# Two gated cross-attention layers, a quantised projection and routed experts

A Trainium2 kernel in raw Bass, and a series of changes to it. Each change is traced through the code, then its result is given.

The kernel runs two cross-attention layers over 2048 tokens and 1601 context rows, then a gated expert mixture, with explicit semaphores on five engines. For each block of 512 queries the tensor engine scores chunks of keys into `MBANK`, and the vector engine reduces them to row maxima one block ahead of their use. Scores go through `SBANK`, the scalar engine exponentiates them into the ring `PB`, and `weigh` accumulates the products with the values in `OBANK`. Denominators, the turned maxima and the output projection share `EBANK`, and `add_heads` adds the gated result into `X`. Counts such as `mx_scored`, `mx_reduced`, `exp_done`, `pv_done`, `p_added` and `x_added` order every reuse of a bank or slot.

## The inputs

The reference program's inputs, by name, type and shape:

~~~text
x: float32 [1, 2048, 256]
ctx_1024: float32 [1, 1601, 256]
g_xattn: float32 [2]
g_ffn: float32 [2]
L0_xattn_Wq: float32 [256, 256]
L0_xattn_bq: float32 [256]
L0_xattn_Wkv: float32 [256, 512]
L0_xattn_bkv: float32 [512]
L0_xattn_Wo: float32 [256, 256]
L0_xattn_bo: float32 [256]
L0_ffn_weight: float32 [256, 256]
L0_ffn_bias: float32 [256]
L1_xattn_w_q: float32 [256, 1024]
L1_xattn_w_k: float32 [256, 1024]
L1_xattn_w_v: float32 [256, 1024]
L1_xattn_w_o: float32 [1024, 256]
L1_ffn_router_w: float32 [8, 256]
L1_ffn_w1: float32 [8, 256, 512]
L1_ffn_w2: float32 [8, 512, 256]
~~~

## The kernel

This version passes the check below. Parts that the changes do not touch are left out, as marked.

~~~python
from contextlib import ExitStack
import concourse.bass as bass
from concourse import mybir
from concourse.alu_op_type import AluOpType as ALU
F32, F16, BF16, U32 = mybir.dt.float32, mybir.dt.float16, mybir.dt.bfloat16, mybir.dt.uint32
I32 = mybir.dt.int32
ACT = mybir.ActivationFunctionType
AX = mybir.AxisListType
T = 2048
E = 256
C = 1601
H = 16
P = 128
NT = T // P
NB = T // 512
KT = -(-C // P)
KLAST = C - (KT - 1) * P
KC = E // P
NEXP = 8
FF = 512
EPS = 1e-5
REL = C - T
TAB0 = (KT - 1) * P - REL
TABW = TAB0 + C - REL + 8 & ~7
WINW = C + 3 * P
CHUNKS = [(0, 401), (401, 400), (801, 400), (1201, 400)]
NCH = len(CHUNKS)
SMALL = 9 * 16
PR = 13
PIECES = [(0, 6), (6, KT - 1), (KT - 1, KT)]
LAG = 3
ROOT_HALF = 0.70710678
class Layer:
    def __init__(self, n, group, dim, scale):
        self.n = n
        self.group = group
        self.dim = dim
        self.scale = scale
        self.groups = H // group
        self.iters = self.groups * NB
        self.units = KT * group
        self.slot = P // group
        self.chunks = group * 4 * NCH
        self.chunk_units = self.units - (8 if n == 0 else 6)
        self.turn_at = self.units - (6 if n == 0 else 4)
        self.den_at = 8 if n == 0 else 4
        self.wo_at = 26 if n == 0 else 18
        self.loads = 16 * (12 if n == 0 else 7)
        self.adds = (KT - 2) * group
def keys(t):
    return P if t < KT - 1 else KLAST
def flamingo_gated_two_layer_kernel(nc, x, ctx, g_xattn, g_ffn, wq0, bq0, wkv0, bkv0, wo0, bo0, fw, fb,
                                    wq1, wk1, wv1, wo1, router, w1, w2, out):
    L0 = Layer(0, 4, 16, 16 ** -0.5)
    L1 = Layer(1, 2, 64, 64 ** -0.5)
    es = ExitStack()
    with es:
        def sb(name, shape, dt):
            return es.enter_context(nc.sbuf_tensor(name, shape, dt))
        def sem(name):
            return es.enter_context(nc.semaphore(name))
        X = sb("X", [P, NT, E], F32)
        XT = sb("XT", [P, KC, T], F32)
        CT = sb("CT", [P, KC, C + 7], F32)
        KS = sb("KS", [P, 2, 4, KT * P], F16)
        QS = sb("QS", [P, 2, 4, T], F16)
        QM = sb("QM", [P, 2, 4, T], BF16)
        PB = sb("PB", [P, PR, 512], F32)
        WOG = sb("WOG", [P, 2, E], F32)
        TAB = sb("TAB", [P, 3, TABW], F16)
        OO = sb("OO", [P, 2, 512], F32)
        ACC = sb("ACC", [P, 2, 512], F32)
        IDF = sb("IDF", [P, P], F32)
        IDH = sb("IDH", [P, 10, P], F16)
        SEL = sb("SEL", [P, P], F32)
        ONES = sb("ONES", [P, P], F32)
        WQ = sb("WQ", [P, 2, KC, P], F32)
        WK = sb("WK", [P, 2, KC, P], F32)
        MX = sb("MX", [P, 4, 4, NCH], F32)
        MN = sb("MN", [P, 4, 4], F32)
        MS = sb("MS", [P, 4, P], F16)
        SLOPE4 = sb("SLOPE4", [P, H], F32)
        STAT = sb("STAT", [P, NT, 6], F32)
        MV = sb("MV", [P, NT, 2], F32)
        VE = sb("VE", [P, NT], F32)
        SD = sb("SD", [P, NT], F32)
        RS = sb("RS", [P, NT], F32)
        NW = sb("NW", [P, NT], F32)
        GATE = sb("GATE", [P, 4], F32)
        GRAW = sb("GRAW", [P, 4], F32)
        BQ = sb("BQ", [P, KC, 2], F32)
        BK = sb("BK", [P, KC], F32)
        QSC = sb("QSC", [P, KC], F32)
        ROWS = sb("ROWS", [1, 3 * E], F32)
        RT = sb("RT", [P, KC, NEXP], F32)
        TW = sb("TW", [P, 4, NT], F32)
        IOT = sb("IOT", [P, NEXP], F32)
        BANK = [es.enter_context(nc.psum_tensor(f"bank{i}", [P, 512], F32)) for i in range(8)]
        XTf = XT[:, :, :].rearrange("p k t -> p (k t)")
        VG = XTf[:, 0:KT * P].rearrange("p (t c) -> p t c", c=P)
        WIN = XTf[:, KT * P:KT * P + (WINW + 1) // 2].bitcast(F16)
        REC = XTf[:, 3400:3912]
        JUNK = [XTf[:, 2900 + 204 * i:3104 + 204 * i].bitcast(BF16) for i in range(2)]
        Y = PB[:, 0:8, :].rearrange("p a c -> p (a c)").rearrange("p (i e) -> p i e", e=E)
        VST = PB[:, 8:12, :].rearrange("p a c -> p (a c)").rearrange("p (s c) -> p s c", s=2)
        QMf = QM[:, :, :, :].rearrange("p a b c -> p (a b c)")
        CX = QMf.bitcast(F32)[:, 0:KT * E].rearrange("p (i e) -> p i e", e=E)
        STG = QMf.bitcast(F16).rearrange("p (s n c) -> p s n c", s=2, n=4)
        QZ = [QMf.bitcast(F32)[:, i * NT * E:(i + 1) * NT * E].rearrange("p (i e) -> p i e", e=E) for i in range(2)]
        STM = [OO[:, :, :].rearrange("p a c -> p (a c)").bitcast(BF16),
               ACC[:, :, :].rearrange("p a c -> p (a c)").bitcast(BF16)]
        KSf = KS[:, :, :, :].rearrange("p a b c -> p (a b c)").bitcast(F32)
        QSf = QS[:, :, :, :].rearrange("p a b c -> p (a b c)").bitcast(F32)
        FW = KSf[:, 0:KC * E].rearrange("p (i e) -> p i e", e=E)
        FZ = [KSf[:, (1 + i) * KC * E:(2 + i) * KC * E].rearrange("p (i e) -> p i e", e=E) for i in range(2)]
        FWT = KSf[:, 3 * KC * E:4 * KC * E].rearrange("p (k o) -> p k o", k=KC)
        W1S = [KSf[:, i * 1024:(i + 1) * 1024].rearrange("p (k f) -> p k f", k=KC) for i in range(2)]
        W2S = [KSf[:, (2 + i) * 1024:(3 + i) * 1024].rearrange("p (k f) -> p k f", k=4) for i in range(2)]
        HT = [QSf[:, i * 2048:(i + 1) * 2048].rearrange("p (f t) -> p f t", f=4) for i in range(2)]
        WV = QSf[:, 0:KC * 1024].rearrange("p (k f) -> p k f", k=KC)
        TABf = TAB[:, :, :].rearrange("p a c -> p (a c)").bitcast(F32)
        wide = lambda i: TABf[:, i * NT * NEXP:(i + 1) * NT * NEXP].rearrange("p (i e) -> p i e", e=NEXP)
        LG, TOP, TIX = wide(0), wide(1), wide(2).bitcast(U32)
        HOT = [wide(3), wide(4)]
        BS = [wide(5), wide(6)]
        GE = TABf[:, 7 * NT * NEXP:8 * NT * NEXP].rearrange("p (e i) -> p e i", i=NT)
        def scratch(name, shape, dt):
            return nc.dram_tensor(name, shape, dt, kind="Internal").ap()
        QH_D = [scratch("qh0", (E, T), F16), scratch("qh1", (1024, T), F16)]
        QL_D = [scratch("ql0", (E, T), F16), scratch("ql1", (1024, T), F16)]
        QM_D = scratch("qm0", (E, T), BF16)
        KH_D = [scratch("kh0", (E, C), F16), scratch("kh1", (1024, C), F16)]
        KL_D = [scratch("kl0", (E, C), F16), scratch("kl1", (1024, C), F16)]
        V_D = [scratch("v0", (KT * P, 512), F32), scratch("v1", (KT * P, 1024), F32)]
        MBANK = BANK[0:2]
        SBANK = BANK[2:5]
        OBANK = BANK[5]
        EBANK = BANK[6:8]
        x_loaded, ctx_loaded, small_loaded = sem("x_loaded"), sem("ctx_loaded"), sem("small_loaded")
        consts = sem("consts")
        tables = sem("tables")
        gates = sem("gates")
        dve_chain = sem("dve_chain")
        pool_chain = sem("pool_chain")
        stats = sem("stats")
# ... lines 146 to 194 left out
        def split(n):
            return n // 4, n % 4, (n // 4) % 2
        def ge(eng, s, n, per, off):
            if isinstance(n, int) and n * per + off <= 0:
                return
            eng.wait_ge(s, n * per + off)
        block = es.enter_context(nc.Block())
        @block.sync
        def _(sp):
            def load(dst, src, s):
                sp.dma_start(dst, src).then_inc(s, 16)
            load(CX[:, 0:KT - 1, :], ctx[0, 0:(KT - 1) * P, :].rearrange("(i p) e -> p i e", p=P), ctx_loaded)
            load(CX[0:KLAST, KT - 1, :], ctx[0, (KT - 1) * P:C, :], ctx_loaded)
            load(X[:, :, :], x[0].rearrange("(i p) e -> p i e", p=P), x_loaded)
            def proj_weights(l, m, par, cols):
                wq, wk = (wq0, wkv0) if l == 0 else (wq1, wk1)
                load(WQ[:, par, :, :], wq.rearrange("(k p) n -> p k n", p=P)[:, :, cols], w_loaded[l][par])
                load(WK[:, par, :, :], wk.rearrange("(k p) n -> p k n", p=P)[:, :, cols], w_loaded[l][par])
            def store_slice(l, m, par, rows):
                for s in (hi_done[l], lo_done[l]):
                    ge(sp, s, m, 8, 8)
                for d, n, w in ((QH_D, 0, T), (QL_D, 1, T), (KH_D, 2, C), (KL_D, 3, C)):
                    sp.dma_start(d[l][rows, :], STG[:, par, n, 0:w]).then_inc(st_out[l][par], 16)
            def store_values(l, n, par):
                kr = keys(n)
                ge(sp, v_evac[l], n, 1 + l, 1 + l)
                w = 512 if l == 0 else 1024
                sp.dma_start(V_D[l][n * P:n * P + kr, :], VST[0:kr, par, 0:w]).then_inc(v_out[l][par], 16)
            def load_stacks(l, g, par):
                L = (L0, L1)[l]
# ... lines 225 to 252 left out
            def load_values(l, g):
                L = (L0, L1)[l]
                for i, (t0, t1) in enumerate(PIECES):
                    if not (isinstance(g, int) and g == 0):
                        sp.wait_ge(pv_done[l], (g * NB - 1) * L.units + t1 * L.group)
                        sp.sem_inc(sp_passed, 1)
                    if t1 < KT:
                        v = V_D[l][t0 * P:t1 * P, :].rearrange("(t p) n -> p t n", p=P)
                        load(VG[:, t0:t1, :], v[:, :, bass.ds(g * P, P)], vg_ld[l][i])
                    else:
                        load(VG[0:KLAST, KT - 1, :], V_D[l][t0 * P:C, bass.ds(g * P, P)], vg_ld[l][i])
            def attention_loads(l):
                L = (L0, L1)[l]
# ... lines 266 to 268 left out
                def next_group(g, par):
                    load_values(l, g - 1)
                    sp.wait_ge(wo_done[l], 2 * NB * (g - 1))
                    sp.sem_inc(sp_passed, 1)
                    load_stacks(l, g, par)
# ... lines 274 to 290 left out
            attention_loads(0)
            sp.wait_ge(pv_done[0], L0.iters * L0.units)
            load(FW[:, :, :], fw.rearrange("(i p) e -> p i e", p=P), fw_loaded)
            load(WV[:, :, :], wv1.rearrange("(k p) n -> p k n", p=P), wv_loaded[1])
# ... lines 295 to 312 left out
            def expert(e, par):
                load(W1S[par], w1[e].rearrange("(k p) f -> p k f", p=P) if isinstance(e, int)
                     else w1[bass.ds(e, 1)].rearrange("o (k p) f -> p (o k) f", p=P), w1_ld[par])
                load(W2S[par], w2[e].rearrange("(k p) f -> p k f", p=P) if isinstance(e, int)
                     else w2[bass.ds(e, 1)].rearrange("o (k p) f -> p (o k) f", p=P), w1_ld[par])
# ... lines 318 to 327 left out
        def _(pool):
            links = [0]
            def plink(ins):
                links[0] += 1
                ins.then_inc(pool_chain, 1)
                pool.wait_ge(pool_chain, links[0])
            plink(nc.gpsimd.memset(IDF[:, :], 0.0))
# ... lines 335 to 344 left out
            nc.gpsimd.iota(IOT[:, :], pattern=[[1, NEXP]], base=0, channel_multiplier=0,
                           allow_small_or_imprecise_dtypes=True).then_inc(consts, 1)
            for k in range(KC):
                inv = lambda j: 2.0 ** ((8 * k + j + 1) / 2) / 4
# ... lines 349 to 353 left out
            nc.gpsimd.iota(KSf[:, 0:TABW], pattern=[[1, TABW]], base=-TAB0, channel_multiplier=-1,
                           allow_small_or_imprecise_dtypes=True).then_inc(consts, 1)
            pool.wait_ge(tables, 3)
            nc.gpsimd.memset(KSf[:, :], 0.0).then_inc(cleared, 1)
# ... lines 358 to 363 left out
            nc.gpsimd.memset(KS[64:65, :, :, :], 1.0).then_inc(cleared, 1)
            def window(nt):
                qb = nt % 4
                if not (isinstance(nt, int) and nt == 0):
                    pool.wait_ge(mx_reduced[0], nt * L0.chunks)
                at = (3 - qb) * 256 + (TAB0 - REL - 3 * P - 3 * 512) // 2
                nc.gpsimd.tensor_copy(WIN[:, :].bitcast(I32), TAB[:, 0, :].bitcast(I32)[:, bass.ds(at, (WINW + 1) // 2)]
                                      ).then_inc(win_ready, 1)
# ... lines 372 to 382 left out
            def sums(n):
                for t in range(2, KT):
                    kr = keys(t)
                    for h in range(2):
                        u = 2 * t + h
                        pool.wait_ge(exp_done[1], L1.units * n + u + 1)
                        if t == 2:
                            pool.wait_ge(acc_begun, 2 * n + h + 1)
                        else:
                            pool.wait_ge(p_added, L1.adds * n + 2 * (t - 3) + h + 1)
                        nc.gpsimd.tensor_tensor(out=ACC[0:kr, h, :], in0=ACC[0:kr, h, :], in1=PB[0:kr, u % PR, :],
                                                op=ALU.add).then_inc(p_added, 1)
            sums(0)
            with pool.Fori(1, L1.iters) as n:
                sums(n)
        @block.scalar
        def _(act):
            def load(dst, src):
                act.dma_start(dst, src).then_inc(small_loaded, 16)
            load(GRAW[:, 0:2], g_xattn.rearrange("(a n) -> a n", a=1).broadcast_to([P, 2]))
            load(GRAW[:, 2:4], g_ffn.rearrange("(a n) -> a n", a=1).broadcast_to([P, 2]))
# ... lines 404 to 406 left out
            with nc.allow_non_contiguous_dma(reason="small"):
                load(BQ[:, :, 0], bq0.rearrange("(k p) -> p k", p=P))
                load(BK[:, :], bkv0[0:E].rearrange("(k p) -> p k", p=P))
                for k in range(KC):
                    load(RT[:, k, :], router.rearrange("e (k p) -> k p e", p=P)[k])
            act.wait_ge(small_loaded, SMALL)
            nc.scalar.activation(GATE[:, :], GRAW[:, :], ACT.Tanh).then_inc(gates, 1)
            def take_transposes(stage, dst, n, even):
                for j in range(n):
                    if (j % 2 == 0) == even:
                        act.wait_ge(tp_done[stage], j + 1)
                        d, w = dst(j)
                        nc.scalar.activation(d, BANK[j % 4][:, 0:w], ACT.Copy).then_inc(tp_evac_a[stage], 1)
            def ctx_dst(j):
                k, b = j & 1, j >> 1
                w = min(512, C - 512 * b)
                return CT[:, k, 512 * b:512 * b + w], w
            def xt_dst(j):
                k, b = j & 1, j >> 1
                return XT[:, k, 512 * b:512 * b + 512], 512
            def root(stage):
                act.wait_ge(var_ready, stage + 1)
                nc.scalar.activation(SD[:, :], VE[:, :], ACT.Sqrt).then_inc(sd_ready, 1)
            def take_values(l):
                w = E if l == 0 else 512
                for n in range(KT):
                    kr, par = keys(n), n & 1
                    if n >= 2:
                        act.wait_ge(v_out[l][par], 16 * (n // 2))
                    for j in range(1 + l):
                        b = (1 + l) * n + j
                        act.wait_ge(pv_proj[l], b + 1)
                        src = BANK[b % 8][0:kr, 0:w]
                        if l == 0:
                            nc.scalar.activation(VST[0:kr, par, 0:512].rearrange("p (h c) -> p h c", c=32)[:, :, 0:16],
                                                 src.rearrange("p (h c) -> p h c", c=16), ACT.Copy).then_inc(v_evac[l], 1)
                        else:
                            nc.scalar.activation(VST[0:kr, par, 512 * j:512 * j + 512], src, ACT.Copy).then_inc(v_evac[l], 1)
            def high_parts(l, m, par):
                for j in range(8):
                    act.wait_ge(pj_done[l], 8 * m + j + 1)
                    b = j & 3
                    w = 512 if j < 4 else min(512, C - 512 * b)
                    dst = STG[:, par, 0 if j < 4 else 2, 512 * b:512 * b + w]
                    if l == 0:
                        bias = BQ[:, m, 0:1] if j < 4 else BK[:, m:m + 1]
                        nc.scalar.activation(dst, BANK[j][:, 0:w], ACT.Identity, bias=bias).then_inc(hi_done[l], 1)
                        if j < 4:
                            nc.scalar.activation(STM[m][:, 512 * b:512 * b + 512], BANK[j][:, :], ACT.Identity,
                                                 bias=BQ[:, m, 1:2], scale=QSC[:, m:m + 1]).then_inc(qm_done, 1)
                    else:
                        nc.scalar.activation(dst, BANK[j][:, 0:w], ACT.Copy).then_inc(hi_done[l], 1)
            def m_rows(l, nt):
                L = (L0, L1)[l]
                g, qb, par = split(nt)
                act.wait_ge(m_turned[l], nt + 1)
                for h in range(L.group):
                    slot = h if l == 0 else 2 * h + 1
                    nc.scalar.activation(QS[64:65, par, slot, bass.ds(qb * 512, 512)],
                                         EBANK[1][32 * h:32 * h + 1, :], ACT.Copy).then_inc(m_row[l], 1)
            def attend(l, n, last):
                L = (L0, L1)[l]
                first = isinstance(n, int) and n == 0
                for u in range(L.units):
                    if u == LAG and not first:
                        take_output(l, n - 1)
                    t, h = divmod(u, L.group)
                    kr = keys(t)
                    act.wait_ge(scored[l], L.units * n + u + 1)
                    if not (first and u < PR):
                        act.wait_ge(pv_done[l], L.units * n + u - PR + 1)
                        if l == 1:
                            pt, ph = divmod(u - PR if u >= PR else u - PR + L.units, 2)
                            back = 0 if u >= PR else 1
                            if pt < 2:
                                act.wait_ge(acc_begun, 2 * n + ph + 1 - 2 * back)
                            else:
                                act.wait_ge(p_added, L.adds * n + 2 * (pt - 2) + ph + 1 - L.adds * back)
                    nc.scalar.activation(PB[0:kr, u % PR, :], SBANK[u % 3][0:kr, :], ACT.Exp,
                                         scale=L.scale).then_inc(exp_done[l], 1)
                    if u == L.turn_at + 1 and not last:
                        m_rows(l, n + 1)
            def take_output(l, e):
                act.wait_ge(pv_done[l], (L0, L1)[l].units * (e + 1))
                ge(act, on_done[l], e, 1, 0)
                nc.scalar.activation(OO[:, 0, :], OBANK[:, :], ACT.Copy).then_inc(osb_done[l], 1)
            def attention(l):
                L = (L0, L1)[l]
                m_rows(l, 0)
                attend(l, 0, False)
                with act.Fori(1, L.iters - 1) as n:
                    attend(l, n, False)
                attend(l, L.iters - 1, True)
                take_output(l, L.iters - 1)
            take_transposes(ctx_t, ctx_dst, 8, True)
            root(0)
            take_transposes(0, xt_dst, 8, True)
            act.wait_ge(vst_const, 1)
            take_values(0)
            act.wait_ge(biases, 1)
            for m in range(KC):
                high_parts(0, m, m)
            attention(0)
# ... lines 510 to 516 left out
            with act.Fori(1, 4) as k:
                for par in range(2):
                    act.wait_ge(st_out[1][par], 64 * k)
                    high_parts(1, 2 * k + par, par)
            attention(1)
            root(3)
            take_transposes(3, xt_dst, 8, True)
            act.wait_ge(e_in, 1)
            nc.scalar.activation(TW[:, 1, :], TW[:, 0, :], ACT.Exp).then_inc(e_out, 1)
            def gelus(e):
                for b in range(4):
                    for f in range(4):
                        i = 4 * b + f
                        act.wait_ge(h_mm, e * 16 + i + 1)
                        if f == 0:
                            ge(act, mo_done, e * 4 + b, 2, -2)
                        nc.scalar.activation(HT[b & 1][:, f, :], BANK[i % 4][:, :], ACT.Gelu).then_inc(h_act, 1)
            gelus(0)
            with act.Fori(1, NEXP) as e:
                gelus(e)
        @block.vector
        def _(dve):
            chain = [0]
            def link(ins):
                chain[0] += 1
                ins.then_inc(dve_chain, 1)
                dve.wait_ge(dve_chain, chain[0])
            def normalise(stage):
# ... lines 545 to 560 left out
            def take_transposes(stage, n, dst):
                for j in range(1, n, 2):
                    dve.wait_ge(tp_done[stage], j + 1)
                    d, w = dst(j)
                    nc.vector.tensor_copy(d, BANK[j % 4][:, 0:w]).then_inc(tp_evac_v[stage], 1)
            def ctx_dst(j):
                k, b = j & 1, j >> 1
                w = min(512, C - 512 * b)
                return CT[:, k, 512 * b:512 * b + w], w
            def xt_dst(j):
                k, b = j & 1, j >> 1
                return XT[:, k, 512 * b:512 * b + 512], 512
            def quantise(src, z0, z1, nt, done):
                n = nt * 8
                s, r = BS[0][:, 0:nt, :], BS[1][:, 0:nt, :]
# ... lines 576 to 587 left out
                link(nc.vector.tensor_tensor(flat(z0), flat(z0), flat(z1), ALU.subtract))
                nc.vector.tensor_tensor(blocks(src), blocks(z0), per(s), ALU.mult).then_inc(done, 1)
            dve.wait_ge(consts, 7)
            for m in range(9):
# ... lines 592 to 608 left out
            def low_parts(l, m, par):
                for j in range(8):
# ... lines 611 to 619 left out
                                                       scalar=BQ[:, m, 0:1] if j < 4 else BK[:, m:m + 1], in1=hi,
                                                       op0=ALU.add, op1=ALU.subtract).then_inc(lo_done[l], 1)
                    else:
                        nc.vector.tensor_tensor(lo, BANK[j][:, 0:w], hi, ALU.subtract).then_inc(lo_done[l], 1)
            def chunk_max(l, nt, c):
                L = (L0, L1)[l]
                h, i, ch = c >> 4, (c >> 2) & 3, c & 3
                k0, w = CHUNKS[ch]
                dve.wait_ge(mx_scored[l], L.chunks * nt + c + 1)
                src = MBANK[c & 1][:, 0:w]
                if l == 0:
                    if c == 0:
                        dve.wait_ge(win_ready, nt + 1)
                    dve.sem_inc(dve_passed, 1)
                    at = (3 - i) * P + k0
                    ins = nc.vector.tensor_tensor_reduce(out=JUNK[c & 1][:, 0:w], in0=src, in1=WIN[:, at:at + w], scale=1.0,
                                                         scalar=-3e38, op0=ALU.add, op1=ALU.max,
                                                         accum_out=MX[:, h, i, ch:ch + 1])
                else:
                    ins = nc.vector.tensor_reduce(MX[:, h, i, ch:ch + 1], src, axis=AX.X, op=ALU.max)
                ins.then_inc(mx_reduced[l], 1)
            def negate_max(l, nt):
                L = (L0, L1)[l]
                g, qb, par = split(nt)
                dve.wait_ge(mx_reduced[l], L.chunks * (nt + 1))
                ge(dve, m_turned[l], nt, 1, 0)
                cols = MS[:, :, 0:32 * L.group:32].rearrange("p i h -> p h i")
                mx = MX[:, 0:L.group, :, :]
                if l == 0:
                    nc.vector.tensor_reduce(MN[:, :, :], mx, axis=AX.X, op=ALU.max, negate=True).then_inc(mn_ready, 1)
                    dve.wait_ge(mn_ready, nt + 1)
                    s4 = SLOPE4[:, bass.ds(4 * g, 4)].unsqueeze(2).broadcast_to([P, 4, 4])
                    nc.vector.tensor_tensor(cols, MN[:, :, :], s4, ALU.mult).then_inc(m_neg[l], 1)
                else:
                    nc.vector.tensor_reduce(cols, mx, axis=AX.X, op=ALU.max, negate=True).then_inc(m_neg[l], 1)
            def reciprocal_piece(l, e, i):
                if i == 0:
                    dve.wait_ge(den_done[l], e + 1)
                at = slice(P * i, P * i + P)
                nc.vector.reciprocal(REC[:, at], EBANK[0][:, at]).then_inc(rec_done[l], 1)
            def divide(l, e):
                dve.wait_ge(rec_done[l], 4 * (e + 1))
                dve.wait_ge(osb_done[l], e + 1)
                nc.vector.tensor_tensor(OO[:, 1, :], OO[:, 0, :], REC[:, :], ALU.mult).then_inc(on_done[l], 1)
            def add_heads(l, e, j):
                g, qb, par = split(e)
                dve.wait_ge(wo_done[l], 2 * e + j + 1)
                ge(dve, x_added[l], e, 2, j)
                xs = X[:, :, :].rearrange("p i e -> p (i e)")[:, bass.ds(qb * 1024 + 512 * j, 512)]
                nc.vector.scalar_tensor_tensor(out=xs, in0=EBANK[j][:, :], scalar=GATE[:, l:l + 1], in1=xs,
                                               op0=ALU.mult, op1=ALU.add).then_inc(x_added[l], 1)
            def finish(l, e):
                for i in range(4):
                    reciprocal_piece(l, e, i)
                divide(l, e)
                for j in range(2):
                    add_heads(l, e, j)
            def begin_sum(n, h):
                dve.wait_ge(exp_done[1], L1.units * n + 3 + h)
                if h == 0:
                    ge(dve, den_done[1], n, 1, 0)
                nc.vector.tensor_tensor(ACC[:, h, :], PB[:, h, :], PB[:, 2 + h, :], ALU.add).then_inc(acc_begun, 1)
            def step(l, n, first, last):
                L = (L0, L1)[l]
                den, wo = L.den_at, L.wo_at
                for c in range(L.chunks):
                    if l == 1 and c in (den + 1, den + 2):
                        begin_sum(n, c - den - 1)
                    if not last:
                        chunk_max(l, n + 1, c)
                    if not first:
                        if c in range(den, den + 12, 3):
                            reciprocal_piece(l, n - 1, (c - den) // 3)
                        if c == den + 11:
                            divide(l, n - 1)
                        if c in (wo, wo + 1):
                            add_heads(l, n - 1, c - wo)
                if not last:
                    negate_max(l, n + 1)
            def attention(l):
                L = (L0, L1)[l]
                for c in range(L.chunks):
                    chunk_max(l, 0, c)
                negate_max(l, 0)
                step(l, 0, True, False)
                with dve.Fori(1, L.iters - 1) as n:
                    step(l, n, False, False)
                step(l, L.iters - 1, False, True)
                finish(l, L.iters - 1)
# ... lines 709 to 723 left out
            quantise(FW, FZ[0], FZ[1], KC, fw_q)
            dve.wait_ge(x_added[0], 2 * L0.iters)
            normalise(1)
            dve.wait_ge(y_ready[1], NT)
            quantise(Y, QZ[0], QZ[1], NT, xd_ready)
            dve.wait_ge(fwt_done, 1)
            nc.vector.tensor_copy(FWT.rearrange("p k o -> p (k o)"), BANK[4][:, :]).then_inc(fwt_evac, 1)
            take_transposes(1, 8, xt_dst)
            for j in range(NT // 2):
# ... lines 733 to 743 left out
            attention(1)
            dve.wait_ge(x_added[1], 2 * L1.iters)
            normalise(3)
            take_transposes(3, 8, xt_dst)
            dve.wait_ge(lg_done, 1)
            link(nc.vector.tensor_copy(LG[:, :, :].rearrange("p i e -> p (i e)"), BANK[4][:, 0:NT * NEXP]))
            for i in range(NT):
                nc.vector.max(TOP[:, i, :], LG[:, i, :]).then_inc(top_done, 1)
            dve.wait_ge(top_done, NT)
            for i in range(NT):
# ... lines 754 to 770 left out
            def combine(e):
                for b in range(4):
                    for i in range(4):
# ... lines 774 to 781 left out
                        if i % 2:
                            ins.then_inc(mo_added, 1)
            combine(0)
            with dve.Fori(1, NEXP) as e:
                combine(e)
        @block.tensor
        def _(pe):
            mm = nc.tensor.matmul
            def turn(stage, n, fill, first):
                for j in range(n):
                    if j >= 4:
                        pe.wait_ge((tp_evac_a, tp_evac_v)[j % 2][stage], j // 2 - 1)
                    fill(j, BANK[j % 4]).then_inc(tp_done[stage], 1)
            def ctx_bank(j, bank):
                k, b = j & 1, j >> 1
                for i in range(4 * b, min(4 * b + 4, KT)):
                    kr = keys(i)
                    last = nc.tensor.transpose(bank[:, (i & 3) * P:(i & 3) * P + kr], CX[0:kr, i, k * P:k * P + P],
                                               IDF[0:kr, 0:kr])
                return last
            def token_bank(ready):
                def fill(j, bank):
                    k, b = j & 1, j >> 1
                    pe.wait_ge(ready, min(4 * b + 4, ready_all.get(id(ready), NT)))
                    for i in range(4):
                        last = nc.tensor.transpose(bank[:, i * P:i * P + P], Y[:, 4 * b + i, k * P:k * P + P], IDF[:, :])
                    return last
                return fill
            ready_all = {id(xd_ready): 1}
            def turned(stage):
                pe.wait_ge(tp_evac_a[stage], 4)
                pe.wait_ge(tp_evac_v[stage], 4)
# ... lines 814 to 840 left out
                                  start=k == 0, stop=k == KC - 1)
                    last.then_inc(pj_done[l], 1)
            def chunk(l, nt, c):
                L = (L0, L1)[l]
                g, qb, par = split(nt)
                h, i, ch = c >> 4, (c >> 2) & 3, c & 3
                k0, w = CHUNKS[ch]
                if c == 0:
                    pe.wait_ge(stack_ld[l], L.loads * (g + 1))
                ge(pe, mx_reduced[l], nt, L.chunks, c - 1)
                at = bass.ds(qb * 512 + P * i, P)
                lhs, rhs = (QM[:, par, h, at], KS[:, par, h, k0:k0 + w]) if l == 0 else \
                    (QS[:, par, 2 * h, at], KS[:, par, 2 * h, k0:k0 + w])
                mm(MBANK[c & 1][:, 0:w], lhs, rhs, start=True, stop=True).then_inc(mx_scored[l], 1)
            def turn_maxima(l, nt):
                pe.wait_ge(m_neg[l], nt + 1)
                ge(pe, x_added[l], nt - 1, 2, 0)
                for i in range(4):
                    last = mm(EBANK[1][:, P * i:P * i + P], MS[:, i, :], IDH[:, 9, :], start=True, stop=True)
                last.then_inc(m_turned[l], 1)
            def score(l, n, u):
                L = (L0, L1)[l]
                g, qb, par = split(n)
                t, h = divmod(u, L.group)
                kr = keys(t)
                ge(pe, exp_done[l], n, L.units, max(u - 2, 0))
                if u == 0:
                    pe.wait_ge(m_row[l], L.group * (n + 1))
                o = SBANK[u % 3][0:kr, :]
                kt, qs = slice(t * P, t * P + kr), bass.ds(qb * 512, 512)
                if l == 0:
                    mm(o, KS[:, par, h, kt], QS[:, par, h, qs], start=True, stop=False)
                    m = 2 * g + (h + 1) // 2
                    at = bass.ds(qb * 512 + TAB0 + REL - t * P, 512)
                    for half in ((0,) if h & 1 else (1, 2)):
                        last = mm(o, IDH[:, m, 0:kr], TAB[:, half, at], start=False, stop=half != 1)
                else:
                    mm(o, KS[:, par, 2 * h, kt], QS[:, par, 2 * h, qs], start=True, stop=False)
                    last = mm(o, KS[:, par, 2 * h + 1, kt], QS[:, par, 2 * h + 1, qs], start=False, stop=True)
                last.then_inc(scored[l], 1)
            def weigh(l, n, u):
                L = (L0, L1)[l]
                g, qb, par = split(n)
                t, h = divmod(u, L.group)
                kr = keys(t)
                pe.wait_ge(exp_done[l], L.units * n + u + 1)
                if u == 0:
                    ge(pe, osb_done[l], n, 1, 0)
# ... lines 889 to 891 left out
                s = slice(L.slot * h, L.slot * h + L.slot)
                mm(OBANK[s, :], VG[0:kr, t, s], PB[0:kr, u % PR, :], start=t == 0, stop=t == KT - 1).then_inc(pv_done[l], 1)
            def denominators(l, e):
                ge(pe, x_added[l], e, 2, 0)
                if l == 0:
                    pe.wait_ge(osb_done[l], e + 1)
                    last = mm(EBANK[0][:, :], SEL[:, :], OO[:, 0, :], start=True, stop=True)
                else:
                    pe.wait_ge(p_added, L1.adds * (e + 1))
                    for h in range(2):
                        last = mm(EBANK[0][64 * h:64 * h + 64, :], ONES[:, 0:64], ACC[:, h, :], start=True, stop=True)
                last.then_inc(den_done[l], 1)
            def output(l, e):
                g, qb, par = split(e)
                pe.wait_ge(on_done[l], e + 1)
                for i in range(4):
                    last = mm(EBANK[i >> 1][:, E * (i & 1):E * (i & 1) + E], OO[:, 1, P * i:P * i + P], WOG[:, par, :],
                              start=True, stop=True)
                    if i & 1:
                        last.then_inc(wo_done[l], 1)
            def step(l, n, first, last):
                L = (L0, L1)[l]
                chunks_at = lambda half: range(min(half * L.chunks // (2 * L.chunk_units), L.chunks),
                                               min((half + 1) * L.chunks // (2 * L.chunk_units), L.chunks))
                def other_work(half):
                    for c in chunks_at(half):
                        if not first and c == L.den_at:
                            denominators(l, n - 1)
                        if not first and c == L.wo_at - 1:
                            output(l, n - 1)
                        if not last:
                            chunk(l, n + 1, c)
# ... lines 924 to 933 left out
            def attention(l):
                L = (L0, L1)[l]
                for c in range(L.chunks):
                    chunk(l, 0, c)
                turn_maxima(l, 0)
                step(l, 0, True, False)
                with pe.Fori(1, L.iters - 1) as n:
                    step(l, n, False, False)
                step(l, L.iters - 1, False, True)
                for u in range(L.units - LAG, L.units):
                    weigh(l, L.iters - 1, u)
                denominators(l, L.iters - 1)
                output(l, L.iters - 1)
# ... lines 947 to 952 left out
            pe.wait_ge(small_loaded, SMALL)
            mm(BANK[7][:, 0:E], ONES[0:1, :], ROWS[0:1, E:2 * E], start=True, stop=True).then_inc(bo_done, 1)
            pe.wait_ge(bo_added, 1)
            values(0)
# ... lines 957 to 962 left out
            pe.wait_ge(fw_q, 1)
            pe.wait_ge(x_added[0], 2 * L0.iters)
            for k in range(KC):
                for i in range(KC):
# ... lines 967 to 989 left out
            attention(1)
            pe.wait_ge(x_added[1], 2 * L1.iters)
            turn(3, 8, token_bank(y_ready[3]), None)
            turned(3)
# ... lines 994 to 1012 left out
            def down(e, b, par):
                for i in range(4):
                    if i == 0:
                        pe.wait_ge(h_act, e * 16 + 4 * b + 4)
                    if i % 2 == 0:
                        ge(pe, mo_added, e, 8, 2 * b + i // 2 - 3)
                    for f in range(4):
                        last = mm(BANK[4 + (2 * b + i // 2) % 4][:, E * (i & 1):E * (i & 1) + E],
                                  HT[b & 1][:, f, P * i:P * i + P], W2S[par][:, f, :], start=f == 0, stop=f == 3)
                    if i % 2:
                        last.then_inc(mo_done, 1)
# ... lines 1024 to 1028 left out
_INS = ['x', 'ctx_1024', 'g_xattn', 'g_ffn', 'L0_xattn_Wq', 'L0_xattn_bq', 'L0_xattn_Wkv', 'L0_xattn_bkv',
        'L0_xattn_Wo', 'L0_xattn_bo', 'L0_ffn_weight', 'L0_ffn_bias', 'L1_xattn_w_q', 'L1_xattn_w_k',
        'L1_xattn_w_v', 'L1_xattn_w_o', 'L1_ffn_router_w', 'L1_ffn_w1', 'L1_ffn_w2']
def kernel(**inputs):
# ... lines 1033 to 1037 left out
    for name in _INS:
        a = np.ascontiguousarray(inputs[name])
        arrays[f"in_{name}"] = a
        args.append(nc.dram_tensor(f"in_{name}", a.shape, mybir.dt.from_np(a.dtype), kind="ExternalInput").ap())
    out = nc.dram_tensor("out", (1, T, E), F32, kind="ExternalOutput").ap()
# ... lines 1043 to 1046 left out
~~~

## The check

Each version is built for the chip and then run in the instruction-level simulator with its race detector on. The run must end, and the outputs must be finite and agree with the reference within bounds. A version can fail by a data race (a PSUM bank conflict among them), a semaphore race, a deadlock, NaN or inf, wrong values, a read of memory that it has not written, or a refusal by the build. The simulator fills memory that was never written with NaN and refuses most reads of bytes that still belong to an earlier tile.

## Change 1, to the kernel above

~~~diff
--- before.py
+++ after.py
@@ -28,6 +28,7 @@
 SMALL = 9 * 16
 PR = 13
 PIECES = [(0, 6), (6, KT - 1), (KT - 1, KT)]
+RECS = 8
 LAG = 3
 ROOT_HALF = 0.70710678
 class Layer:
@@ -44,7 +45,7 @@
         self.chunk_units = self.units - (8 if n == 0 else 6)
         self.turn_at = self.units - (6 if n == 0 else 4)
         self.den_at = 8 if n == 0 else 4
-        self.wo_at = 26 if n == 0 else 18
+        self.wo_at = 30 if n == 0 else 23
         self.loads = 16 * (12 if n == 0 else 7)
         self.adds = (KT - 2) * group
 def keys(t):
@@ -100,7 +101,7 @@
         VG = XTf[:, 0:KT * P].rearrange("p (t c) -> p t c", c=P)
         WIN = XTf[:, KT * P:KT * P + (WINW + 1) // 2].bitcast(F16)
         REC = XTf[:, 3400:3912]
-        JUNK = [XTf[:, 2900 + 204 * i:3104 + 204 * i].bitcast(BF16) for i in range(2)]
+        JUNK = [XTf[:, 2700 + 204 * i:2904 + 204 * i].bitcast(BF16) for i in range(3)]
         Y = PB[:, 0:8, :].rearrange("p a c -> p (a c)").rearrange("p (i e) -> p i e", e=E)
         VST = PB[:, 8:12, :].rearrange("p a c -> p (a c)").rearrange("p (s c) -> p s c", s=2)
         QMf = QM[:, :, :, :].rearrange("p a b c -> p (a b c)")
@@ -132,8 +133,8 @@
         KH_D = [scratch("kh0", (E, C), F16), scratch("kh1", (1024, C), F16)]
         KL_D = [scratch("kl0", (E, C), F16), scratch("kl1", (1024, C), F16)]
         V_D = [scratch("v0", (KT * P, 512), F32), scratch("v1", (KT * P, 1024), F32)]
-        MBANK = BANK[0:2]
-        SBANK = BANK[2:5]
+        MBANK = BANK[0:3]
+        SBANK = BANK[3:5]
         OBANK = BANK[5]
         EBANK = BANK[6:8]
         x_loaded, ctx_loaded, small_loaded = sem("x_loaded"), sem("ctx_loaded"), sem("small_loaded")
@@ -482,7 +483,7 @@
                                 act.wait_ge(acc_begun, 2 * n + ph + 1 - 2 * back)
                             else:
                                 act.wait_ge(p_added, L.adds * n + 2 * (pt - 2) + ph + 1 - L.adds * back)
-                    nc.scalar.activation(PB[0:kr, u % PR, :], SBANK[u % 3][0:kr, :], ACT.Exp,
+                    nc.scalar.activation(PB[0:kr, u % PR, :], SBANK[u % 2][0:kr, :], ACT.Exp,
                                          scale=L.scale).then_inc(exp_done[l], 1)
                     if u == L.turn_at + 1 and not last:
                         m_rows(l, n + 1)
@@ -626,13 +627,13 @@
                 h, i, ch = c >> 4, (c >> 2) & 3, c & 3
                 k0, w = CHUNKS[ch]
                 dve.wait_ge(mx_scored[l], L.chunks * nt + c + 1)
-                src = MBANK[c & 1][:, 0:w]
+                src = MBANK[c % 3][:, 0:w]
                 if l == 0:
                     if c == 0:
                         dve.wait_ge(win_ready, nt + 1)
                     dve.sem_inc(dve_passed, 1)
                     at = (3 - i) * P + k0
-                    ins = nc.vector.tensor_tensor_reduce(out=JUNK[c & 1][:, 0:w], in0=src, in1=WIN[:, at:at + w], scale=1.0,
+                    ins = nc.vector.tensor_tensor_reduce(out=JUNK[c % 3][:, 0:w], in0=src, in1=WIN[:, at:at + w], scale=1.0,
                                                          scalar=-3e38, op0=ALU.add, op1=ALU.max,
                                                          accum_out=MX[:, h, i, ch:ch + 1])
                 else:
@@ -655,10 +656,11 @@
             def reciprocal_piece(l, e, i):
                 if i == 0:
                     dve.wait_ge(den_done[l], e + 1)
-                at = slice(P * i, P * i + P)
+                w = 512 // RECS
+                at = slice(w * i, w * i + w)
                 nc.vector.reciprocal(REC[:, at], EBANK[0][:, at]).then_inc(rec_done[l], 1)
             def divide(l, e):
-                dve.wait_ge(rec_done[l], 4 * (e + 1))
+                dve.wait_ge(rec_done[l], RECS * (e + 1))
                 dve.wait_ge(osb_done[l], e + 1)
                 nc.vector.tensor_tensor(OO[:, 1, :], OO[:, 0, :], REC[:, :], ALU.mult).then_inc(on_done[l], 1)
             def add_heads(l, e, j):
@@ -669,7 +671,7 @@
                 nc.vector.scalar_tensor_tensor(out=xs, in0=EBANK[j][:, :], scalar=GATE[:, l:l + 1], in1=xs,
                                                op0=ALU.mult, op1=ALU.add).then_inc(x_added[l], 1)
             def finish(l, e):
-                for i in range(4):
+                for i in range(RECS):
                     reciprocal_piece(l, e, i)
                 divide(l, e)
                 for j in range(2):
@@ -688,9 +690,9 @@
                     if not last:
                         chunk_max(l, n + 1, c)
                     if not first:
-                        if c in range(den, den + 12, 3):
-                            reciprocal_piece(l, n - 1, (c - den) // 3)
-                        if c == den + 11:
+                        if c in range(den, den + 2 * RECS, 2):
+                            reciprocal_piece(l, n - 1, (c - den) // 2)
+                        if c == den + 2 * RECS - 1:
                             divide(l, n - 1)
                         if c in (wo, wo + 1):
                             add_heads(l, n - 1, c - wo)
@@ -847,11 +849,11 @@
                 k0, w = CHUNKS[ch]
                 if c == 0:
                     pe.wait_ge(stack_ld[l], L.loads * (g + 1))
-                ge(pe, mx_reduced[l], nt, L.chunks, c - 1)
+                ge(pe, mx_reduced[l], nt, L.chunks, max(c - 2, 0))
                 at = bass.ds(qb * 512 + P * i, P)
                 lhs, rhs = (QM[:, par, h, at], KS[:, par, h, k0:k0 + w]) if l == 0 else \
                     (QS[:, par, 2 * h, at], KS[:, par, 2 * h, k0:k0 + w])
-                mm(MBANK[c & 1][:, 0:w], lhs, rhs, start=True, stop=True).then_inc(mx_scored[l], 1)
+                mm(MBANK[c % 3][:, 0:w], lhs, rhs, start=True, stop=True).then_inc(mx_scored[l], 1)
             def turn_maxima(l, nt):
                 pe.wait_ge(m_neg[l], nt + 1)
                 ge(pe, x_added[l], nt - 1, 2, 0)
@@ -863,10 +865,10 @@
                 g, qb, par = split(n)
                 t, h = divmod(u, L.group)
                 kr = keys(t)
-                ge(pe, exp_done[l], n, L.units, max(u - 2, 0))
+                ge(pe, exp_done[l], n, L.units, u - 1)
                 if u == 0:
                     pe.wait_ge(m_row[l], L.group * (n + 1))
-                o = SBANK[u % 3][0:kr, :]
+                o = SBANK[u % 2][0:kr, :]
                 kt, qs = slice(t * P, t * P + kr), bass.ds(qb * 512, 512)
                 if l == 0:
                     mm(o, KS[:, par, h, kt], QS[:, par, h, qs], start=True, stop=False)
~~~

`MBANK` becomes three banks and `SBANK` two, with indices and waits changed on the tensor, vector and scalar engines, `JUNK` gets three slices, the reciprocal eight pieces, and `wo_at` moves later. Two things are to be checked: whether the `mx_reduced` wait frees `MBANK[c % 3]` before every rewrite, including across query blocks, and whether the `JUNK` slices stay clear of `WIN` and `REC`, with successive writes of each ordered.

`chunk` writes and `chunk_max` reads `MBANK[c % 3]`. For c >= 3 the wait is `mx_reduced` at chunks * nt + c - 2, so reductions through c - 3 are done, and c - 3 was the bank's last occupant. For c = 0, 1, 2 the offset is 0, so the whole previous block is reduced, including chunk 63 in `MBANK[0]` for layer 0 and chunk 31 in `MBANK[1]` for layer 1. `score` waits for exponentials through u - 2; units of 52 and 26 are even, so two `SBANK` entries alternate cleanly across blocks.

`WIN` spans columns 1664 to 2657, the `JUNK` slices 2700 to 3312, and `REC` begins at 3400. A slice of 204 columns holds 408 BF16 elements, above 401. `chunk_max` for c follows matmul c, which followed reduction c - 3, the previous write of `JUNK[c % 3]`; the first three follow the whole previous block.

`divide` comes after chunk `den + 2 * RECS - 1`, 23 or 19, and `output` waits for it before chunks 29 or 22, so neither engine blocks the other.

Verdict: it passes the check.

Result: the version passed the check.

## Change 2, on top of change 1

~~~diff
--- before.py
+++ after.py
@@ -101,7 +101,7 @@
         VG = XTf[:, 0:KT * P].rearrange("p (t c) -> p t c", c=P)
         WIN = XTf[:, KT * P:KT * P + (WINW + 1) // 2].bitcast(F16)
         REC = XTf[:, 3400:3912]
-        JUNK = [XTf[:, 2700 + 204 * i:2904 + 204 * i].bitcast(BF16) for i in range(3)]
+        JUNK = [XTf[:, 2900 + 204 * i:3104 + 204 * i].bitcast(BF16) for i in range(2)]
         Y = PB[:, 0:8, :].rearrange("p a c -> p (a c)").rearrange("p (i e) -> p i e", e=E)
         VST = PB[:, 8:12, :].rearrange("p a c -> p (a c)").rearrange("p (s c) -> p s c", s=2)
         QMf = QM[:, :, :, :].rearrange("p a b c -> p (a b c)")
@@ -633,7 +633,7 @@
                         dve.wait_ge(win_ready, nt + 1)
                     dve.sem_inc(dve_passed, 1)
                     at = (3 - i) * P + k0
-                    ins = nc.vector.tensor_tensor_reduce(out=JUNK[c % 3][:, 0:w], in0=src, in1=WIN[:, at:at + w], scale=1.0,
+                    ins = nc.vector.tensor_tensor_reduce(out=JUNK[c & 1][:, 0:w], in0=src, in1=WIN[:, at:at + w], scale=1.0,
                                                          scalar=-3e38, op0=ALU.add, op1=ALU.max,
                                                          accum_out=MX[:, h, i, ch:ch + 1])
                 else:
~~~

`JUNK` returns to two slices starting at column 2900, indexed by `c & 1`, while `MBANK` keeps three banks and `chunk` keeps its `max(c - 2, 0)` wait. Two things are to be checked: whether the waits on `mx_scored` and `mx_reduced` order each write of `JUNK[c & 1]` after chunk `c - 2`'s write, and whether the two slices lie clear of `WIN` and `REC`.

In block 0, `chunk_max` for c = 0 writes 401 elements of `JUNK[0]`, and for c = 2 it writes 400 elements of the same slice. Ahead of the second stands the wait for `mx_scored` at 3, which proves matmul 2 complete. Matmul 2 itself asked for `mx_reduced` at max(2 - 2, 0) = 0, where `ge` returns at once. No wait between the two vector instructions requires `mx_reduced` at 1, the count that marks the first write complete. In general matmul c awaits reductions through c - 3, while the slice was last written at c - 2. Sharing a queue does not close this: the Trainium skill's VectorE page calls the drain a start-to-start gap, not a data-visibility fence.

`WIN` ends at column 1664 + 993 = 2657, the slices span 2900 to 3308, and `REC` starts at 3400, so the layout is clear. The fault is the order of the two writes alone. The maxima leave through `accum_out` into different columns of `MX`, so a chip's maxima would not change with which discarded write lands last; the race detector still rejects the version.

Verdict: it fails with a data race.

Result: the version failed with a data race.

~~~text
RaceCondition: Single-core race (core 0)
WRITE(XT) without proper synchronization with prior op WRITE(XT) which is DVE instruction #115, but this WRITE is only synchronized with DVE instructions through #114.
Prior Instruction I-2630 : DVE TENSOR_TENSOR_REDUCE_ADD_MAX out=[dt.bfloat16@XT_set+5800:[[8192, 128], [1, 401]], dt.float32@MX_set:[[64, 128], [1, 1]]] in=[dt.float32@bank0_set:[[512, 128], [1, 401]], dt.float16@XT_set+3712:[[8192, 128], [1, 401]], -300000000000000000000000000000000000000, 1] isa_opcode=174 verify=True op_name=TENSOR_TENSOR_REDUCE_ADD_MAX rd1_en=True subdim=0 shape=CustomDveShape.TTSS imm2=0.0 row=1 perf_max=0 stateful=False 
[cut]
~~~

## Change 3, on top of change 1

~~~diff
--- before.py
+++ after.py
@@ -101,7 +101,7 @@
         VG = XTf[:, 0:KT * P].rearrange("p (t c) -> p t c", c=P)
         WIN = XTf[:, KT * P:KT * P + (WINW + 1) // 2].bitcast(F16)
         REC = XTf[:, 3400:3912]
-        JUNK = [XTf[:, 2700 + 204 * i:2904 + 204 * i].bitcast(BF16) for i in range(3)]
+        JUNK = [XTf[:, 2900 + 204 * i:3104 + 204 * i].bitcast(BF16) for i in range(2)]
         Y = PB[:, 0:8, :].rearrange("p a c -> p (a c)").rearrange("p (i e) -> p i e", e=E)
         VST = PB[:, 8:12, :].rearrange("p a c -> p (a c)").rearrange("p (s c) -> p s c", s=2)
         QMf = QM[:, :, :, :].rearrange("p a b c -> p (a b c)")
@@ -633,7 +633,7 @@
                         dve.wait_ge(win_ready, nt + 1)
                     dve.sem_inc(dve_passed, 1)
                     at = (3 - i) * P + k0
-                    ins = nc.vector.tensor_tensor_reduce(out=JUNK[c % 3][:, 0:w], in0=src, in1=WIN[:, at:at + w], scale=1.0,
+                    ins = nc.vector.tensor_tensor_reduce(out=JUNK[c & 1][:, 0:w], in0=src, in1=WIN[:, at:at + w], scale=1.0,
                                                          scalar=-3e38, op0=ALU.add, op1=ALU.max,
                                                          accum_out=MX[:, h, i, ch:ch + 1])
                 else:
@@ -849,7 +849,7 @@
                 k0, w = CHUNKS[ch]
                 if c == 0:
                     pe.wait_ge(stack_ld[l], L.loads * (g + 1))
-                ge(pe, mx_reduced[l], nt, L.chunks, max(c - 2, 0))
+                ge(pe, mx_reduced[l], nt, L.chunks, c - 1)
                 at = bass.ds(qb * 512 + P * i, P)
                 lhs, rhs = (QM[:, par, h, at], KS[:, par, h, k0:k0 + w]) if l == 0 else \
                     (QS[:, par, 2 * h, at], KS[:, par, 2 * h, k0:k0 + w])
~~~

`JUNK` returns to two slices indexed by `c & 1`, and `chunk` waits for `mx_reduced` at `c - 1`, while `MBANK` keeps three banks. Two things are to be checked: whether `MBANK[c % 3]` has been read before `chunk` rewrites it at the start of a query block, and whether each write of `JUNK[c & 1]` is ordered after the previous write of that slice.

At c = 0 the wait is `mx_reduced` at chunks * nt - 1. In layer 1 that covers chunks 0 to 30, and `MBANK[0]` last held chunk 30. In layer 0 it covers 0 to 62, but `MBANK[0]` last held chunk 63. For block 1 the tensor engine has passed `turn_maxima(l, 0)`, whose `m_neg` comes from `negate_max` after 64 reductions. For block n + 2, `score` of unit 51 in block n needs 50 exponentials, and the scalar engine places `m_rows(l, n + 1)` after unit 47. That requires `m_turned` at n + 2, hence `m_neg` at n + 2, hence 64 * (n + 2) reductions, chunk 63 included. At c = 1 the whole previous block is counted; from c = 2 reductions through c - 2 exceed the needed c - 3.

`chunk_max` for c follows matmul c, which awaited reductions through c - 2, the previous write of `JUNK[c & 1]`. Across blocks, 64 is even, so c = 0 and 1 reuse the slices of 62 and 63. `negate_max` has already waited on the vector queue for all 64 reductions of that block.

Verdict: it passes the check.

Result: the version passed the check.

## Change 4, to the kernel above

~~~diff
--- before.py
+++ after.py
@@ -44,7 +44,7 @@
         self.chunk_units = self.units - (8 if n == 0 else 6)
         self.turn_at = self.units - (6 if n == 0 else 4)
         self.den_at = 8 if n == 0 else 4
-        self.wo_at = 26 if n == 0 else 18
+        self.wo_at = 30 if n == 0 else 23
         self.loads = 16 * (12 if n == 0 else 7)
         self.adds = (KT - 2) * group
 def keys(t):
~~~

`wo_at` moves from 26 to 30 in layer 0 and from 18 to 23 in layer 1, so `output` and `add_heads` come later in each step. Two things are to be checked: whether `output` and `add_heads` still meet in an order in which neither engine waits forever, and whether `EBANK` is drained by `add_heads` before `turn_maxima` and `denominators` write it again.

In the step for block n the vector engine issues `divide(l, n - 1)` after chunk `den + 11`, 19 in layer 0 and 15 in layer 1. The tensor engine calls `output(l, n - 1)` before chunk `wo_at - 1`, now 29 and 22. Its wait for `on_done` depends on chunks through 19 or 15, all issued earlier. `add_heads` follows `chunk_max` at c = 30 and 31, or 23 and 24, and waits for `wo_done`, which `output` raises ahead of those chunks. Chunk 30 needs reductions through 28, which the vector engine reaches before it waits. All positions lie below 64 and 32, so every call is still made.

`output` fills both `EBANK` entries, and the two `add_heads` calls of block e raise `x_added` to 2 * (e + 1). `denominators(l, e)` waits for 2 * e, which covers block e - 1. `turn_maxima(l, n + 1)` waits for 2 * n, which covers block n - 1. Its other wait, `m_neg` at n + 2, is raised by `negate_max` after the vector engine's chunk loop, where those `add_heads` calls already stand, so it adds no circle.

Verdict: it passes the check.

Result: the version passed the check.

## Change 5, on top of change 1

~~~diff
--- before.py
+++ after.py
@@ -849,7 +849,7 @@
                 k0, w = CHUNKS[ch]
                 if c == 0:
                     pe.wait_ge(stack_ld[l], L.loads * (g + 1))
-                ge(pe, mx_reduced[l], nt, L.chunks, max(c - 2, 0))
+                ge(pe, mx_reduced[l], nt, L.chunks, c - 1)
                 at = bass.ds(qb * 512 + P * i, P)
                 lhs, rhs = (QM[:, par, h, at], KS[:, par, h, k0:k0 + w]) if l == 0 else \
                     (QS[:, par, 2 * h, at], KS[:, par, 2 * h, k0:k0 + w])
~~~

The wait on `mx_reduced` in `chunk` returns to `c - 1`, while `MBANK` and `JUNK` keep three entries indexed by `c % 3`. Two things are to be checked: whether the last reader of `MBANK[c % 3]` has finished before `chunk` rewrites it at the start of a query block, and whether successive writes of one `JUNK` slice are ordered across that boundary.

Layer 0 has 64 chunks a block, and 63 % 3 = 0, so `MBANK[0]` last holds chunk 63 when chunk 0 of the next block rewrites it. The wait at c = 0 is 64 * nt - 1, which counts only through chunk 62. The missing order comes from the maxima. Before block 1 the tensor engine runs `turn_maxima(l, 0)`, which needs `m_neg` from `negate_max`, and that waits for 64 reductions. Before block n + 2 it passes `score` of unit 51 in block n, which needs 50 exponentials; `m_rows(l, n + 1)` precedes the 49th and requires `m_turned`, hence `m_neg`, hence 64 * (n + 2) reductions. In layer 1 `MBANK[0]` last holds chunk 30, inside the count of 32 * nt - 1. At c = 1 both layers count the full previous block, and later chunks await c - 2, beyond the needed c - 3.

`JUNK[0]` at c = 0 was last written by chunk 63, and slices 1 and 2 by chunks 61 and 62. On the vector queue `negate_max` waits for `L.chunks * (nt + 1)` reductions before the next block's `chunk_max`. Inside a block, matmul c has awaited reduction c - 3.

Verdict: it passes the check.

Result: the version passed the check.
